# A change to a kernel

A Trainium2 kernel in raw Bass. Each change is traced through the code before it is run; then its result is given, and at the end why.

## The inputs

From the reference program:

~~~python
kernel_name = 'mk_prb_d1_jaxref_r4_6372e9'
_drawn_inputs = setup_inputs
def setup_inputs(seed: int=0):
    np.random.seed(seed)
    _w = jnp.asarray
    def _L0_attn_setup():
        import jax, jax.numpy as jnp
        import numpy as np
        EMBED_DIM = 256
        NUM_HEADS = 16
        HEAD_DIM = EMBED_DIM // NUM_HEADS
        NUM_FEATS = 64
        YAT_EPS = 0.1
        BATCH = 4
        SEQ = 1024
        def _spherical_features(x, projection):
            x_norm = x / (jnp.linalg.norm(x, axis=-1, keepdims=True) + 1e-08)
            proj = jnp.einsum('bhsd,hfd->bhsf', x_norm, projection)
            return jax.nn.relu(proj) + YAT_EPS
        key = jax.random.key(seed)
        ks = jax.random.split(key, 6)
        s = 1.0 / np.sqrt(EMBED_DIM)
        return {'x': jax.random.normal(ks[0], (BATCH, SEQ, EMBED_DIM), jnp.float32), 'Wq': jax.random.normal(ks[1], (EMBED_DIM, EMBED_DIM), jnp.float32) * s, 'bq': jnp.zeros((EMBED_DIM,), jnp.float32), 'Wk': jax.random.normal(ks[2], (EMBED_DIM, EMBED_DIM), jnp.float32) * s, 'bk': jnp.zeros((EMBED_DIM,), jnp.float32), 'Wv': jax.random.normal(ks[3], (EMBED_DIM, EMBED_DIM), jnp.float32) * s, 'bv': jnp.zeros((EMBED_DIM,), jnp.float32), 'Wo': jax.random.normal(ks[4], (EMBED_DIM, EMBED_DIM), jnp.float32) * s, 'bo': jnp.zeros((EMBED_DIM,), jnp.float32), 'projection': jax.random.normal(ks[5], (NUM_HEADS, NUM_FEATS, HEAD_DIM), jnp.float32)}
    _L0_attn_in = _L0_attn_setup()
    def _L0_ffn_setup():
        import jax, jax.numpy as jnp
        import numpy as np
        NUM_EXPERTS = 8
        TOP_K = 2
        CAP_RATIO = 1.25
        INIT_STD = 0.02
        key = jax.random.key(seed)
        k1, k2, k3, k4 = jax.random.split(key, 4)
        B, T, H, F = (4, 512, 256, 1024)
        x = jax.random.normal(k1, (B, T, H), jnp.float32)
        router_w = jax.random.normal(k2, (NUM_EXPERTS, H), jnp.float32) * INIT_STD
        w1 = jax.random.normal(k3, (NUM_EXPERTS, H, F), jnp.float32) * INIT_STD
        w2 = jax.random.normal(k4, (NUM_EXPERTS, F, H), jnp.float32) * INIT_STD
        return {'x': x, 'router_w': router_w, 'w1': w1, 'w2': w2}
    _L0_ffn_in = _L0_ffn_setup()
    _d = {'L0_attn_x': _L0_attn_in['x'], 'L0_attn_Wq': _L0_attn_in['Wq'], 'L0_attn_bq': _L0_attn_in['bq'], 'L0_attn_Wk': _L0_attn_in['Wk'], 'L0_attn_bk': _L0_attn_in['bk'], 'L0_attn_Wv': _L0_attn_in['Wv'], 'L0_attn_bv': _L0_attn_in['bv'], 'L0_attn_Wo': _L0_attn_in['Wo'], 'L0_attn_bo': _L0_attn_in['bo'], 'L0_attn_projection': _L0_attn_in['projection'], 'L0_ffn_router_w': _L0_ffn_in['router_w'], 'L0_ffn_w1': _L0_ffn_in['w1'], 'L0_ffn_w2': _L0_ffn_in['w2']}
    _x0 = _d['L0_attn_x']
    _d['L0_attn_x'] = jax.random.normal(jax.random.fold_in(jax.random.key(seed), 1), (8, 1024, 256), dtype=_x0.dtype)
    del _x0
    return _d
def setup_inputs(seed=0):
    import zlib
    import numpy as np
    out = dict(_drawn_inputs(seed))
    spreads = {'L0_attn_bq': (0.0, 0.8),
     'L0_attn_bk': (0.0, 0.8),
     'L0_attn_bv': (0.0, 0.1),
     'L0_attn_bo': (0.0, 0.1)}
    factors = {'L0_attn_Wq': 5.889, 'L0_attn_Wk': 5.289, 'L0_attn_Wv': 2.89, 'L0_attn_projection': 8.0}
    for name, (base, spread) in spreads.items():
        noise = np.random.default_rng([zlib.crc32(name.encode()), seed]).standard_normal(out[name].shape)
        drawn = base * np.exp(spread * noise) if base else spread * noise
        out[name] = jnp.asarray(drawn.astype(out[name].dtype))
    for name, factor in factors.items():
        out[name] = (out[name] * factor).astype(out[name].dtype)
    return out
~~~

## The kernel

This version passes the check below. Parts that the changes do not touch are left out, as marked.

~~~python
from contextlib import ExitStack
import concourse.bass as bass
from concourse import mybir
P = 128
B, S, D = 8, 1024, 256
H, HD, F = 16, 16, 64
E, TOPK, FF = 8, 2, 1024
N = B * S
CAP = int(1.25 * N * TOPK / E) + 1
NT = S // P
HT = NT // 2
HS = HT * P
KC = D // P
PAIRS = H // 2
KVW = 2 * (HD + 1)
WCOLS = 3 * D + E
TS = 256
PT = N * TOPK // TS
MT = (N * TOPK + E * (P - 1)) // P - PT
assert MT - PT >= E - 1
RROWS = -(-CAP // TS) * TS
TRASH = E * RROWS
DUMP = TRASH + TS
META_ROWS = DUMP + N * TOPK
GRP = 8
XR = 4
HALVES = 6
XT = 4
NG = -(-MT // GRP)
LASTG = MT - (NG - 1) * GRP
assert LASTG >= 5 and NG > 2 and XR == XT
def blocks(t):
    return 2 if t < PT else 1
def done(t):
    return sum(blocks(k) for k in range(t))
def ring(t):
    return 16 * sum(blocks(k) for k in range(t % XR, t + 1, XR))
W_SCALE = 16.0
R_SCALE = 256.0
H_SCALE = 64.0
P_SCALE = 1.0 / 16.0
EPSF = 0.1 * P_SCALE
MAGIC = 1597463007.0
F32, F16, I32, U32 = mybir.dt.float32, mybir.dt.float16, mybir.dt.int32, mybir.dt.uint32
ALU = mybir.AluOpType
ACT = mybir.ActivationFunctionType
AX = mybir.AxisListType
PASSES = ((0, 0), (0, 1), (1, 0))
LANES = ((0, 1), (2, 3))
def prep(*names):
    return [("prep", n) for n in names]
def attn(*names):
    return [("attn", n) for n in names]
BODY = (attn("vsum", "kvT") + prep("xT0", "xT1") + attn("rank", "cn", "ab0", "ab1", "ab2", "ab3")
        + prep("xT2", "xT3") + attn("ab4", "ab5", "ab6", "ab7") + prep("v0", "v1", "nrm0", "v2", "v3", "nrmT0") + attn("oT0", "oT1")
        + attn("out0", "out1", "oT2", "oT3") + prep("nrm1", "v4", "v5", "nrmT1") + attn("out2", "out3")
        + prep("v6", "v7"))
PREP = [u for u in BODY if u[0] == "prep"]
ATTN = [u for u in BODY if u[0] == "attn"]
TAIL = [w for u in ATTN for w in (attn("tab") if u[1] == "ab3" else []) + [u]]
PER = {"prep": len(PREP), "attn": len(ATTN)}
SMALL_BANKS = 3
SIDE = ("kvT", "cn", "nrm0", "nrmT0", "out0", "nrm1", "nrmT1")
BIG_BANKS = 4
ACT_READS = {"xT0", "xT1", "xT2", "xT3", "oT0", "oT1", "oT2", "oT3", "nrm0", "nrm1", "vsum", "cn"} | {f"v{t}" for t in range(NT)}
QK_USES, FEAT_USES, QF_USES = 2 * 4, 2 * NT + 2 * PAIRS, 2 * PAIRS
def reader(name):
    return "act" if name in ACT_READS else "dve"
def uses(part, b):
    return PREP if part == "prep" else TAIL if b == B - 1 else ATTN
def reads(use, b):
    def same(part):
        return [u for u in part if reader(u[1]) == reader(use[1])]
    return b * len(same(PREP if use[0] == "prep" else ATTN)) + same(uses(use[0], b)).index(use) + 1
SEQ = ([(u[0], u[1], 0) for u in PREP]
       + [(u[0], u[1], b + (u[0] == "prep")) for b in range(B - 1) for u in BODY]
       + [(u[0], u[1], B - 1) for u in TAIL])
RINGS = {side: [u for u in SEQ if (u[1] in SIDE) == side] for side in (False, True)}
SLOT = {use: n for ring in RINGS.values() for n, use in enumerate(ring)}
def small_use(use, b):
    side = use[1] in SIDE
    n, depth = SLOT[(use[0], use[1], b)], 1 if side else SMALL_BANKS
    return SMALL_BANKS if side else n % SMALL_BANKS, RINGS[side][n - depth] if n >= depth else None
class Chain:
    def __init__(self, sem, per):
        self.sem, self.per = sem, per
    def start(self, eng, b):
        self.eng, self.base, self.n = eng, b * self.per, 0
    def step(self, ins):
        self.n += 1
        ins.then_inc(self.sem, 1)
    def wait(self):
        self.eng.wait_ge(self.sem, self.base + self.n)
    def link(self, ins):
        self.step(ins)
        self.wait()
    def end(self):
        assert self.n == self.per, (self.n, self.per)
def moe_attention(nc, x, Wq, bq, Wk, bk, Wv, bv, Wo, bo, proj_t, router_t, w1, w2, out):
    xrows = x.rearrange("b s d -> (b s) d")
    orows = out.rearrange("b s d -> (b s) d")
    xs = nc.dram_tensor("xn_split", [N + P, 2 * D], F16, kind="Internal").ap()
    meta = nc.dram_tensor("slot_table", [META_ROWS, 2], I32, kind="Internal").ap()
    with ExitStack() as ctx:
        def sb(name, shape, dt):
            return ctx.enter_context(nc.sbuf_tensor(name, shape, dt))
        def sem(name):
            return ctx.enter_context(nc.semaphore(name))
        bank = [ctx.enter_context(nc.psum_tensor(f"bank{i}", [P, 512], F32)) for i in range(8)]
# ... lines 110 to 134 left out
        AREA = 177792
        EXPERT = 4 * 2 * 1024
# ... lines 137 to 207 left out
        slot_i = view([2, NT], I32)
        rec = view([2, NT, 2], I32)
        tb = v32.rearrange("p a b -> p (a b)")
        vtmp = rq.rearrange("p a b c -> p (a b c)").bitcast(F32)[:, 0:4 * D].rearrange("p (t n) -> p t n", t=4)
# ... lines 212 to 246 left out
        xn_ready = sem("xn_ready")
        xs_stored = [sem(f"xs_stored{i}") for i in range(2)]
        prep_filled, attn_filled = sem("prep_filled"), sem("attn_filled")
        prep_read, attn_read = sem("prep_read"), sem("attn_read")
        prep_taken, attn_taken = sem("prep_taken"), sem("attn_taken")
        filled = {"prep": prep_filled, "attn": attn_filled}
        read = {("prep", "dve"): prep_read, ("attn", "dve"): attn_read, ("prep", "act"): prep_taken, ("attn", "act"): attn_taken}
        qk_filled = sem("qk_filled")
        qk_high = sem("qk_high")
        qk_squared = sem("qk_squared")
        qk_split = sem("qk_split")
        vp_ready = sem("vp_ready")
        vsum_ready = sem("vsum_ready")
        feat_filled = sem("feat_filled")
        feat_relu = sem("feat_relu")
        qf_split = sem("qf_split")
        kv_tile_done = sem("kv_tile_done")
        kvt_copied = sem("kvt_copied")
        kvf_ready = sem("kvf_ready")
        kv_split = sem("kv_split")
        masks_ready = sem("masks_ready")
        gate_in, gate_exp = sem("gate_in"), sem("gate_exp")
        slots_ready = sem("slots_ready")
        table_cleared = sem("table_cleared")
        meta_stored = sem("meta_stored")
        o_ready, o_high = sem("o_ready"), sem("o_high")
        o_split = sem("o_split")
        out_stored = [sem(f"out_stored{i}") for i in range(2)]
        w_in = [sem(f"w_in{i}") for i in range(4)]
        w_hi, w_lo = sem("w_hi"), sem("w_lo")
        dve_prep, dve_attn, dve_table = sem("dve_prep"), sem("dve_attn"), sem("dve_table")
        tab_found = sem("tab_found")
        meta_in = sem("meta_in")
        rows_in = [sem(f"rows_in{i}") for i in range(XR)]
        rows_turned = [sem(f"rows_turned{i}") for i in range(XT)]
        mh_filled, mh_silu = sem("mh_filled"), sem("mh_silu")
        mh_split = sem("mh_split")
        mh_step = sem("mh_step")
        my_filled, my_read = sem("my_filled"), sem("my_read")
        added = sem("added")
        block = ctx.enter_context(nc.Block())
        def small_ap(phase, part, name, b, eng=None):
            i, before = small_use((part, name), b)
            if eng is not None and before is not None:
                use = before[0:2]
                eng.wait_ge(read[use[0], reader(use[1])], reads(use, before[2]))
            return small[i]
        def nth(part, name, b):
            return b * PER[part] + uses(part, b).index((part, name)) + 1
        def wait_read(eng, part, name, b, wait=None):
            (wait or (lambda e, s_, v_: e.wait_ge(s_, v_)))(eng, read[part, reader(name)], reads((part, name), b))
        def x_in(b, half):
            return x_half[(2 * b + half) % HALVES]
        def f16(a):
            return a[:, :].bitcast(F16)
        def rows(ap, first, count):
            return ap[bass.ds(first, count), :]
        def hold(eng, s, value):
            eng.wait_ge(s, value)
# ... lines 306 to 308 left out
        def w_load(sp, e, c):
# ... lines 310 to 313 left out
            else:
                src = w2_rows[bass.ds(e * FF + (c - 2) * 4 * P, 4 * P), :].rearrange("(c p) d -> p c d", p=P)
                dst = raw.rearrange("p (c d) -> p c d", c=4)
            if e == 0 and c >= 2 or e == 1 and c < 2:
                hold(sp, w_lo, e * 4 + c - 1)
            elif e > 1:
                hold(sp, w_lo, e * 4 + c - 3)
            sp.dma_start(dst, src).then_inc(w_in[c % 2 if e == 0 else c], 16)
        def x_load(sp, b, half):
            src = xrows[b * S + half * HS:b * S + half * HS + HS, :].rearrange("(t p) d -> p t d", p=P)
            n = 2 * b + half - HALVES
            if n >= 0:
                wait_read(sp, "attn", f"out{2 * (n % 2) + 1}", n // 2)
            if b > 0:
                sp.wait_ge(x_loaded[half], b * 16)
            sp.dma_start(x_in(b, half), src).then_inc(x_loaded[half], 16)
        def xs_store(sp, b, half):
            dst = xs[bass.ds(b * S + half * HS, HS), :].rearrange("(t p) n -> p t n", p=P)
            hold(sp, xl_split, b * 2 + half + 1)
            sp.dma_start(dst, xhl[half].rearrange("p t h n -> p t (h n)")).then_inc(xs_stored[half], 16)
        def out_store(sp, b, k):
            dst = orows[bass.ds(b * S + k * 2 * P, 2 * P), :].rearrange("(t p) d -> p t d", p=P)
            wait_read(sp, "attn", f"out{k}", b, hold)
            sp.dma_start(dst, osb[k % 2]).then_inc(out_stored[k % 2], 16)
        def sp_turn(sp, b, phase, x_next=True):
            body = phase == "body"
            if body and x_next:
                x_load(sp, b + 2, 0)
                x_load(sp, b + 2, 1)
# ... lines 343 to 351 left out
        def rows_turn(sp, t):
            sp.wait_ge(rows_in[t % XR], ring(t))
            if t >= XT:
                sp.wait_ge(mh_filled, (t - XT) * 4 + 4)
            for a in range(blocks(t)):
                sp.dma_start_transpose(moe_xT[t % XT][:, :, a * P:(a + 1) * P], xg[:, t % XR, a, :]).then_inc(rows_turned[t % XT], 16)
# ... lines 358 to 395 left out
        def w_high(act, e, c):
            raw = c % 2 if e == 0 else c
            hold(act, w_in[raw], (c // 2 + 1 if e == 0 else e + 2 if c < 2 else e) * 16)
            nc.scalar.activation(we_parts[:, e, c, 0, :], w_raw[raw], ACT.Copy, scale=R_SCALE).then_inc(w_hi, 1)
        def qk_read_half(act, b, half, n0=0, n1=4):
            for n in range(n0, n1):
                side, m = n // 2, n % 2
                act.wait_ge(qk_filled, b * QK_USES + half * 4 + n + 1)
                nc.scalar.activation(sq[:, side, m, :], big[n][:, :], ACT.Square,
                                     bias=bqk_w[:, side, m:m + 1]).then_inc(qk_squared, 1)
                nc.scalar.activation((q_hl, k_hl)[side][half][:, m, 0, :], big[n][:, :], ACT.Identity,
                                     bias=bqk_w[:, side, m:m + 1]).then_inc(qk_high, 1)
        def k_relu(act, b, g):
            for j in range(4):
                n = g * 4 + j
                act.wait_ge(feat_filled, b * FEAT_USES + n + 1)
                if j == 0 and g >= 2:
                    act.wait_ge(kv_tile_done, b * NT + 2 * (g - 1))
                nc.scalar.activation(rk[g % 2][:, :, :, j * P:(j + 1) * P],
                                     big[j][:, :].rearrange("p (t m f) -> p t m f", t=2, m=KC), ACT.Relu).then_inc(feat_relu, 1)
        def q_relu(act, b, half, p0, p1):
            for p_ in range(p0, p1):
                n = 2 * NT + half * PAIRS + p_
                act.wait_ge(feat_filled, b * FEAT_USES + n + 1)
                nc.scalar.activation(rq[:, p_, 0, :], big[n % BIG_BANKS][:, :], ACT.Relu).then_inc(feat_relu, 1)
        def take(act, phase, part, name, b):
            act.wait_ge(filled[part], nth(part, name, b))
            return small_ap(phase, part, name, b)
        def xn_high(act, b, half, first=False):
            if not first:
                hold(act, xs_stored[half], b * 16)
            act.wait_ge(xn_ready, b * 2 + half + 1)
            nc.scalar.copy(xhl[half][:, :, 0, :], xn[:, half]).then_inc(xn_split, 1)
        def xT_copy(act, phase, b, half):
            for j in range(2):
                src = f16(take(act, phase, "prep", f"xT{2 * half + j}", b)).rearrange("p (t c q) -> p c t q", t=2, c=4)
                dst = xT[half].rearrange("p c (t q) -> p c t q", q=P)[:, :, 2 * j:2 * j + 2, :]
                nc.scalar.copy(dst, src).then_inc(prep_taken, 1)
        def v_copy(act, phase, b, t):
            nc.scalar.copy(v32[:, t, :], take(act, phase, "prep", f"v{t}", b)[:, 0:D + E]).then_inc(prep_taken, 1)
        def squares_copy(act, phase, b, half):
            nc.scalar.copy(nT, take(act, phase, "prep", f"nrm{half}", b)[:, :]).then_inc(prep_taken, 1)
        def resid_rows(act, b, half):
            act.wait_ge(resid_scales, b * 2 + 2)
            x_rows = x_in(b, half)
            for t in range(HT):
                n = half * HT + t
                ins = nc.scalar.activation(x_rows[:, t, :], x_rows[:, t, :], ACT.Identity, bias=shift[:, b % 2, n:n + 1],
                                           scale=grow[:, b % 2, n:n + 1])
            ins.then_inc(resid_ready, 1)
        def o_hi(act, b, half):
            act.wait_ge(o_ready, b * 2 + half + 1)
            if half == 1:
                act.wait_ge(attn_filled, nth("attn", "oT1", b))
            nc.scalar.copy(o_hl.rearrange("p t l (h d) -> p l t h d", h=H)[:, 0], nd[half][:, :, :, 0:HD]).then_inc(o_high, 1)
        def oT_copy(act, phase, b, half):
            for j in range(2):
                src = f16(take(act, phase, "attn", f"oT{2 * half + j}", b)).rearrange("p (t c q) -> p t c q", t=2, c=4)
                nc.scalar.copy(oT[:, 2 * j:2 * j + 2], src).then_inc(attn_taken, 1)
        def act_turn(act, b, phase):
# ... lines 456 to 471 left out
            nc.scalar.copy(cn_b.rearrange("p h d -> p (h d)"), take(act, phase, "attn", "cn", b)[:, 0:H * (HD + 1)]) \
                .then_inc(attn_taken, 1)
            act.wait_ge(attn_filled, nth("attn", f"ab{HT - 1}", b))
            q_relu(act, b, 1, 0, PAIRS)
            if body:
# ... lines 477 to 505 left out
        def silu(act, t, u, first):
            for j in range(4):
                act.wait_ge(mh_filled, t * 4 + j + 1)
                if not first:
                    act.wait_ge(mh_split, t * 4 + j - 3)
                n = 2 * blocks(t) * P
                nc.scalar.activation(h32[j].rearrange("p a b -> p (a b)")[:, 0:n], big[j][:, 0:n], ACT.Silu,
                                     scale=1.0 / R_SCALE).then_inc(mh_silu, 1)
        def y_scale(act, t, u, first):
            act.wait_ge(my_filled, t + 1)
            if not first:
                act.wait_ge(added, 16 * done(t - 1))
            yb = bank[6 + u % 2]
            for a in range(blocks(t)):
                nc.scalar.activation(y_sb[u % 2][:, a, :], yb[:, a * D:(a + 1) * D], ACT.Copy,
                                     scale=mt[:, u % GRP, a, 1:2].bitcast(F32)).then_inc(my_read, 1)
# ... lines 522 to 554 left out
            def group(g, first=False, last=False):
                for u in range(LASTG if last else GRP):
                    silu(act, g * GRP + u, u, first and u == 0)
                    if g * GRP + u < 4 * (E - 1):
                        w_high(act, (g * GRP + u) // 4 + 1, u % 4)
                    if not (first and u == 0):
                        y_scale(act, g * GRP + u - 1, u - 1 + GRP, first and u <= 2)
# ... lines 562 to 566 left out
        def qk_project(pe, b, half, first):
            for n in range(4):
                t = half * 4 + n
                side, m = n // 2, n % 2
                if half == 1:
                    pe.wait_ge(qk_split, b * QK_USES + n + 1)
                elif not first:
                    pe.wait_ge(qf_split, (b - 1) * QF_USES + 12 + n + 1)
                if n == 0:
                    wait_read(pe, "prep", f"xT{2 * half + 1}", b)
                for i, (wl, xl) in enumerate(PASSES):
                    for k in range(KC):
                        c0 = side * D + m * P
                        mm = nc.tensor.matmul(big[n][:, :], w_hl[:, wl, k, c0:c0 + P], xT[half][:, xl * KC + k, :],
                                              start=(i == 0 and k == 0), stop=(i == 2 and k == KC - 1))
                mm.then_inc(qk_filled, 1)
        def x_transpose(pe, phase, b, half):
            pe.wait_ge(xl_split, b * 2 + half + 1)
            for j in range(2):
                dst = f16(small_ap(phase, "prep", f"xT{2 * half + j}", b, pe)).rearrange("p (t c q) -> p t c q", t=2, c=4)
                if j == 0:
                    pe.wait_ge(xn_split, b * 2 + half + 1)
                for tl in range(2):
                    for hl in range(2):
                        for k in range(KC):
                            mm = nc.tensor.transpose(dst[:, tl, hl * KC + k, :],
                                                     xhl[half][:, 2 * j + tl, hl, k * P:(k + 1) * P], ident16[:, :])
                mm.then_inc(prep_filled, 1)
        def v_project(pe, phase, b, t):
            half, tl = t // HT, t % HT
            dst = small_ap(phase, "prep", f"v{t}", b, pe)
            if tl == 0:
                wait_read(pe, "prep", f"xT{2 * half + 1}", b)
            for i, (xl, wl) in enumerate(PASSES):
                for k in range(KC):
                    mm = nc.tensor.matmul(dst[:, 0:D + E], xT[half][:, xl * KC + k, tl * P:(tl + 1) * P],
                                          w_hl[:, wl, k, 2 * D:], start=(i == 0 and k == 0), stop=(i == 2 and k == KC - 1))
            mm.then_inc(prep_filled, 1)
        def square_sums(pe, phase, b, half):
            dst = small_ap(phase, "prep", f"nrm{half}", b, pe)
            pe.wait_ge(qk_squared, b * QK_USES + half * 4 + 4)
            for g in range(4):
                mm = nc.tensor.matmul(dst[32 * g:32 * g + 32, :], hsel[:, :], sq[:, g // 2, g % 2, :], start=True, stop=True)
            mm.then_inc(prep_filled, 1)
        def square_turn(pe, phase, b, half):
            dst = small_ap(phase, "prep", f"nrmT{half}", b, pe)
            for t in range(HT):
                mm = nc.tensor.transpose(dst[:, t * P:(t + 1) * P], nT[:, t * P:(t + 1) * P], ident32[:, :])
            mm.then_inc(prep_filled, 1)
        def k_features(pe, b, g):
            if g % 2 == 0:
                pe.wait_ge(qk_split, b * QK_USES + g // 2 * 4 + 4)
            for lanes in LANES:
                for j in lanes:
                    n = g * 4 + j
                    if g == 0:
                        pe.wait_ge(qk_split, b * QK_USES + 4 + n + 1)
                    else:
                        pe.wait_ge(feat_relu, b * FEAT_USES + n - BIG_BANKS + 1)
# ... lines 626 to 636 left out
        def bias_project(pe):
            wait_read(pe, "prep", "nrmT1", 0)
            for i, (bl, wl) in enumerate(PASSES):
                for m in range(KC):
                    mm = nc.tensor.matmul(kvbank[0:1, 0:D], bv_hl[:, bl, m:m + 1], wo_hl[:, wl, m, :],
                                          start=(i == 0 and m == 0), stop=(i == 2 and m == KC - 1))
            mm.then_inc(bias_through, 1)
        def kv_sum(pe, b, t):
# ... lines 645 to 651 left out
            for m in range(KC):
                for s in range(2):
                    for j in range(4):
                        h = 8 * m + 2 * j + s
                        c = 2 * m + s
                        mm = nc.tensor.matmul(kvbank[32 * j:32 * j + 32, c * F:(c + 1) * F], vp[:, t, h, :],
                                              rk[t // 2 % 2][:, t % 2, m, (2 * j + s) * F:(2 * j + s + 1) * F],
                                              start=(t == 0 and c == 0), stop=(t == NT - 1), skip_group_check=True)
            mm.then_inc(kv_tile_done, 1)
        def q_features(pe, b, half, m):
            for lanes in LANES:
                for j in lanes:
                    n = 2 * NT + half * PAIRS + m * 4 + j
                    if half == 0 and m == 0:
                        pe.wait_ge(feat_relu, b * FEAT_USES + n - BIG_BANKS + 1)
                    else:
# ... lines 668 to 675 left out
        def attend(pe, phase, b, t):
            half, tl = t // HT, t % HT
            dst = small_ap(phase, "attn", f"ab{t}", b, pe)
            if tl == 0:
                pe.wait_ge(qf_split, b * QF_USES + (half + 1) * PAIRS)
                pe.wait_ge(kv_split, b + 1)
            for p_ in range(PAIRS):
                for i, (rl, kl) in enumerate(PASSES):
                    mm = nc.tensor.matmul(dst[:, p_ * KVW:(p_ + 1) * KVW], rq[:, p_, rl, tl * P:(tl + 1) * P],
                                          kv_hl[:, kl, p_, :], start=(i == 0), stop=(i == 2))
            mm.then_inc(attn_filled, 1)
        def o_transpose(pe, phase, b, half):
            for j in range(2):
                dst = f16(small_ap(phase, "attn", f"oT{2 * half + j}", b, pe)).rearrange("p (t c q) -> p t c q", t=2, c=4)
                if j == 0:
                    pe.wait_ge(o_split, b * 2 + half + 1)
                for tl in range(2):
                    for hl in range(2):
                        for m in range(KC):
                            mm = nc.tensor.transpose(dst[:, tl, hl * KC + m, :],
                                                     o_hl[:, 2 * j + tl, hl, m * P:(m + 1) * P], ident16[:, :])
                mm.then_inc(attn_filled, 1)
        def o_project(pe, phase, b, half):
            for j in range(2):
                dst = small_ap(phase, "attn", f"out{2 * half + j}", b, pe)
                wait_read(pe, "attn", f"oT{2 * half + j}", b)
                if b == 0 and half == 0 and j == 0:
                    pe.wait_ge(bias_placed, 16 * 4)
                nc.tensor.matmul(dst[:, :], r_ones[0:2, :], bo_two[0:2, :], start=True, stop=False)
                for tl in range(2):
                    for i, (ol, wl) in enumerate(PASSES):
                        for m in range(KC):
                            mm = nc.tensor.matmul(dst[:, tl * D:(tl + 1) * D], oT[:, 2 * j + tl, ol * KC + m, :],
                                                  wo_hl[:, wl, m, :], start=False,
                                              stop=(tl == 1 and i == 2 and m == KC - 1))
                mm.then_inc(attn_filled, 1)
        def count_ranks(pe, phase, b):
            dst = small_ap(phase, "attn", "rank", b, pe)
            pe.wait_ge(masks_ready, b + 1)
            m16f = m16.rearrange("p t e -> p (t e)")
            nc.tensor.matmul(dst[:, 0:(NT + 1) * E], tri[:, :], m16f, start=True, stop=False, skip_group_check=True)
            for s in range(1, NT + 1):
                mm = nc.tensor.matmul(dst[:, s * E:(NT + 1) * E], ones16[:, :], m16f[:, 0:(NT + 1 - s) * E],
                                      start=False, stop=(s == NT), skip_group_check=True)
            mm.then_inc(attn_filled, 1)
        def table_turn(pe, phase, b):
            dst = small_ap(phase, "attn", "tab", b, pe)
            pe.wait_ge(tab_found, 1)
            for k in range(2):
                mm = nc.tensor.transpose(dst[0:1, k * P:(k + 1) * P], tab_col[:, k:k + 1], ident32[:, :])
            mm.then_inc(attn_filled, 1)
        def pe_turn(pe, b, phase):
            body = phase == "body"
# ... lines 729 to 738 left out
            nc.tensor.matmul(dst[:, 0:H * (HD + 1)], cfeat[:, :], vsum.rearrange("p h d -> p (h d)"),
                             start=True, stop=True).then_inc(attn_filled, 1)
            dst = small_ap(phase, "attn", "kvT", b, pe)
            pe.wait_ge(kvt_copied, b + 1)
            for m in range(KC):
                mm = nc.tensor.transpose(dst[:, m * P:(m + 1) * P], kvt[:, m * P:(m + 1) * P], ident32[:, :])
            mm.then_inc(attn_filled, 1)
            if body:
                x_transpose(pe, phase, b + 1, 0)
# ... lines 748 to 751 left out
            nc.tensor.matmul(dst[:, 0:PAIRS * KVW], cfeat[:, :], kvf.rearrange("p a c -> p (a c)"),
                             start=True, stop=True).then_inc(attn_filled, 1)
            for t in range(HT - 1):
                attend(pe, phase, b, t)
# ... lines 756 to 790 left out
        def hidden(pe, t, u, first):
# ... lines 792 to 795 left out
            for j in range(4):
                if not first:
                    pe.wait_ge(mh_silu, t * 4 + j - 3)
                for i2 in range(2):
                    c = 2 * j + i2
                    for i, (wl, xl) in enumerate(PASSES):
                        for k in range(KC):
                            mm = nc.tensor.matmul(
                                big[j][:, i2 * n:(i2 + 1) * n],
                                we[:, bass.ds(e * EXPERT + (k * 2048 + wl * 1024 + c * P), P)],
                                moe_xT[t % XT][:, xl * KC + k, 0:n], start=(i == 0 and k == 0), stop=(i == 2 and k == KC - 1))
                mm.then_inc(mh_filled, 1)
            return e
        def expert_out(pe, t, u, first, e):
# ... lines 810 to 813 left out
            for a in range(blocks(t)):
                for c in range(FF // P):
                    for i, (hl, wl) in enumerate(PASSES):
                        off = (2 + c // 4) * 2048 + wl * 1024 + (c % 4) * D
                        mm = nc.tensor.matmul(yb[:, a * D:(a + 1) * D], hT[u % 2][:, c, hl, a * P:(a + 1) * P],
                                              we[:, bass.ds(e * EXPERT + off, D)],
                                              start=(c == 0 and i == 0), stop=(c == FF // P - 1 and i == 2))
            mm.then_inc(my_filled, 1)
        @block.tensor
        def _(pe):
# ... lines 824 to 851 left out
            def group(g, e, first=False, last=False):
                for u in range(LASTG if last else GRP):
                    t = g * GRP + u
                    e_next = hidden(pe, t, u, first and u == 0)
                    if not (first and u == 0):
                        expert_out(pe, t - 1, u - 1 + GRP, first and u <= 2, e)
                    e = e_next
                return e
# ... lines 860 to 864 left out
        def x_low(pool, b, half):
            hold(pool, xn_split, b * 2 + half + 1)
            nc.gpsimd.tensor_tensor(xhl[half][:, :, 1, :], xn[:, half], xhl[half][:, :, 0, :], ALU.subtract).then_inc(xl_split, 1)
        def v_total(pool, b):
            wait_read(pool, "prep", "v7", b, hold)
            nc.gpsimd.tensor_tensor(vtmp, v32[:, 0:4, 0:D], v32[:, 4:8, 0:D], ALU.add).then_inc(pool_prep, 1)
            hold(pool, pool_prep, b * 2 + 1)
            nc.gpsimd.tensor_tensor(vtmp[:, 0:2, :], vtmp[:, 0:2, :], vtmp[:, 2:4, :], ALU.add).then_inc(pool_prep, 1)
            hold(pool, pool_prep, b * 2 + 2)
            nc.gpsimd.tensor_tensor(vsum[:, :, 0:HD], vtmp[:, 0, :].rearrange("p (h d) -> p h d", h=H),
                                    vtmp[:, 1, :].rearrange("p (h d) -> p h d", h=H), ALU.add).then_inc(vsum_ready, 1)
        def norm_refine(pool, b, half):
            g = nc.gpsimd
            steps = [b * 13]
            def link(ins, apart=False):
                ins.then_inc(pool_norm, 1)
                steps[0] += 1
                if apart:
                    hold(pool, pool_norm, steps[0])
                else:
                    pool.wait_ge(pool_norm, steps[0])
            hold(pool, norm_guess, b + 1)
            for _ in range(3):
                link(g.tensor_tensor(nu, nsq, ny, ALU.mult))
                link(g.tensor_tensor(nu, nu, ny, ALU.mult), apart=True)
                link(g.tensor_scalar(nu, nu, -0.5, 1.5, ALU.mult, ALU.add))
                link(g.tensor_tensor(ny, ny, nu, ALU.mult))
            link(g.tensor_tensor(nu, nsq, ny, ALU.mult), apart=True)
            g.tensor_scalar(norm[:, half], nu, 1e-8 * W_SCALE, None, ALU.add).then_inc(norm_ready, 1)
        def scatter(pool, b, phase):
            pool.wait_ge(slots_ready, b + 1)
            for n in range(TOPK * NT):
                k, t = n // NT, n % NT
                if phase == "body" and n == 5:
                    pool.wait_ge(qk_filled, (b + 1) * QK_USES + 5)
                if phase == "body" and n == 10:
                    pool.wait_ge(attn_filled, nth("attn", "out1", b))
                nc.gpsimd.indirect_dma_start(meta, bass.IndirectOffsetOnAxis(slot_i[:, k, t:t + 1], 0),
                                             rec[:, k, t, :], None).then_inc(meta_stored, 16)
        def pool_turn(pool, b, phase):
            if phase == "tail":
                scatter(pool, b, phase)
                return
            for half in range(2):
                x_low(pool, b + 1, half)
            scatter(pool, b, phase)
            norm_refine(pool, b + 1, 1)
            v_total(pool, b + 1)
        @block.gpsimd
        def _(pool):
            g = nc.gpsimd
            ch = Chain(pool_first, 20)
            ch.start(pool, 0)
            ch.step(g.memset(clear, 0))
            ch.step(g.memset(zero_rows, 0.0))
            ch.wait()
            g.memset(clear.rearrange("p (a c) -> p a c", c=2)[:, :, 0:1], N).then_inc(slots_cleared, 1)
            ch.step(g.memset(ident16[:, :], 0.0))
            ch.step(g.memset(ident32[:, :], 0.0))
            ch.step(g.memset(tri[:, :], 1.0))
            ch.step(g.memset(ones16[:, :], 1.0))
            ch.step(g.memset(r_ones, R_SCALE))
            ch.step(g.memset(cfeat[:, :], EPSF))
# ... lines 928 to 932 left out
                                        pattern=[[-1, P]], channel_multiplier=1))
            ch.step(g.affine_select(out=tri[:, :], in_=tri[:, :], compare_op=ALU.is_gt, fill=0.0, base=0,
                                    pattern=[[1, P]], channel_multiplier=-1))
            ch.link(g.affine_select(out=hsel[:, :], in_=hsel[:, :], compare_op=ALU.is_ge, fill=0.0, base=0,
                                    pattern=[[-HD, 32]], channel_multiplier=1))
            ch.link(g.affine_select(out=hsel[:, :], in_=hsel[:, :], compare_op=ALU.is_ge, fill=0.0, base=HD - 1,
                                    pattern=[[HD, 32]], channel_multiplier=-1))
            ch.step(g.iota(iota_i[:, :], pattern=[[1, 32]], base=0, channel_multiplier=0))
            ch.step(g.iota(tok_i, pattern=[[P, NT]], base=0, channel_multiplier=1))
            ch.step(g.iota(dump_i, pattern=[[1, TOPK], [P * TOPK, NT]], base=DUMP, channel_multiplier=TOPK))
            ch.step(g.memset(vp, 0.0))
            ch.link(g.memset(kvf, 0.0))
            assert ch.n == ch.per, ch.n
            for half in range(2):
                x_low(pool, 0, half)
            norm_refine(pool, 0, 1)
            v_total(pool, 0)
            pool.wait_ge(table_cleared, 16)
            pool_turn(pool, 0, "body")
            for b in range(1, B - 1):
                pool_turn(pool, b, "body")
            pool_turn(pool, B - 1, "tail")
            wait_read(pool, "attn", "tab", B - 1)
            pool.wait_ge(kv_tile_done, B * NT)
            pool.wait_ge(meta_stored, 16 * TOPK * NT * B)
            pool.wait_ge(zero_stored, 16)
            for n in range(2):
                pool.wait_ge(xs_stored[n], 16 * B)
            last_row = pool.to_reg(N - 1)
            def meta_load(t, u):
                row = pool.value_load(tab[0:1, 1, bass.ds(t, 1)], min_val=0, max_val=TRASH)
                src = meta[bass.ds(row, blocks(t) * P), :].rearrange("(a p) c -> p a c", p=P)
                pool.dma_start(mt[:, u % GRP, 0:blocks(t), :], src).then_inc(meta_in, 16)
            def gather(t, u):
                if t >= XR:
                    pool.wait_ge(rows_turned[t % XT], ring(t - XR))
                if t >= 4:
                    hold(pool, meta_in, t * 16 + 16)
                for a in range(blocks(t)):
                    nc.gpsimd.indirect_dma_start(xg[:, t % XR, a, :], None, xs,
                                                 bass.IndirectOffsetOnAxis(mt[:, u % GRP, a, 0:1], 0)).then_inc(rows_in[t % XR], 16)
            def add_out(t, u):
                hold(pool, my_read, done(t + 1))
                for a in range(blocks(t)):
                    nc.gpsimd.indirect_dma_start(orows, bass.IndirectOffsetOnAxis(mt[:, u % GRP, a, 0:1], 0),
                                                 y_sb[u % 2][:, a, :], None, bounds_check=last_row, oob_is_err=False,
                                                 compute_op=ALU.add).then_inc(added, 16)
            def group(g, first=False, last=False):
                for u in range(LASTG if last else GRP):
                    t = g * GRP + u
                    if not (last and u >= LASTG - 3):
                        gather(t + 3, u + 3)
                    if not (first and u == 0):
                        hold(pool, added, 16 * done(t))
                    if not (last and u >= LASTG - 4):
                        meta_load(t + 4, u + 4)
                    if first and u == 0:
                        for n in range(2):
                            pool.wait_ge(out_stored[n], 16 * 2 * B)
# ... lines 992 to 1003 left out
        def rsqrt_guess(ch, y, a, u, ready=None):
            ch.link(v.tensor_scalar(u.bitcast(I32), a.bitcast(I32), 1, None, ALU.arith_shift_right))
            ins = v.tensor_scalar(y.bitcast(I32), u.bitcast(I32), -1.0, MAGIC, ALU.mult, ALU.add)
            if ready is None:
                ch.link(ins)
            else:
                ins.then_inc(ready, 1)
        def rsqrt(ch, y, a, u):
            rsqrt_guess(ch, y, a, u)
            for _ in range(3):
                ch.link(v.tensor_tensor(u, a, y, ALU.mult))
                ch.link(v.scalar_tensor_tensor(u, u, -0.5, y, ALU.mult, ALU.mult))
                ch.link(v.scalar_tensor_tensor(y, u, 1.5, y, ALU.add, ALU.mult))
        chp, cha = Chain(dve_prep, 0), Chain(dve_attn, 0)
        def row_sums(dve, b):
            for half in range(2):
                hold(dve, x_loaded[half], (b + 1) * 16)
            for t in range(NT):
                chp.step(v.bn_stats(bn[:, t, :], x_in(b, t // HT)[:, t % HT, :]))
            chp.wait()
            for t in range(NT):
                chp.step(v.bn_aggr(mv[:, t, :], bn[:, t, :]))
        def row_factors(dve, b):
            chp.wait()
            chp.link(v.tensor_scalar(va, mv[:, :, 1], 1e-5, None, ALU.add))
            if b > 1:
                dve.wait_ge(resid_ready, b * 2 - 2)
            rsqrt(chp, vy, va, vu)
            v.tensor_scalar(grow[:, b % 2], vy, 1.0, None, ALU.add).then_inc(resid_scales, 1)
            v.scalar_tensor_tensor(shift[:, b % 2], mv[:, :, 0], -1.0, vy, ALU.mult, ALU.mult).then_inc(resid_scales, 1)
        def normalise_rows(dve, b, half, first=False):
            if not first:
                dve.wait_ge(xl_split, b * 2 + half - 1)
            for t in range(HT):
                n = half * HT + t
                ins = v.tensor_scalar(xn[:, half, t, :], x_in(b, half)[:, t, :], mv[:, n, 0:1], vy[:, n:n + 1],
                                      ALU.subtract, ALU.mult)
                if t < HT - 1:
                    chp.step(ins)
            ins.then_inc(xn_ready, 1)
        def drain(dve, phase, part, name, b):
            dve.wait_ge(filled[part], nth(part, name, b))
            return small_ap(phase, part, name, b)
        def w_low(dve, e, c):
            dve.wait_ge(w_hi, e * 4 + c + 1)
            v.scalar_tensor_tensor(we_parts[:, e, c, 1, :], w_raw[c % 2 if e == 0 else c], R_SCALE, we_parts[:, e, c, 0, :],
                                   ALU.mult, ALU.subtract).then_inc(w_lo, 1)
        def qk_halves(dve, b, half, n0=0, n1=4):
            for n in range(n0, n1):
                side, m = n // 2, n % 2
                dst = (q_hl, k_hl)[side][half]
                dve.wait_ge(qk_high, b * QK_USES + half * 4 + n + 1)
                v.scalar_tensor_tensor(dst[:, m, 1, :], big[n][:, :], bqk_w[:, side, m:m + 1], dst[:, m, 0, :],
                                       ALU.add, ALU.subtract).then_inc(qk_split, 1)
# ... lines 1058 to 1072 left out
        def v_over_norm(dve, b, half, ch):
            ts = slice(half * HT, (half + 1) * HT)
            wait_read(dve, "prep", f"v{half * 4 + 3}", b)
            dst = vp[:, ts]
            rnf = rn.rearrange("p t g e -> p t (g e)").unsqueeze(3)
            if half == 1:
                dve.wait_ge(norm_ready, b + 1)
            ch.link(v.reciprocal(rn, norm[:, half, :, 2:4, :]))
            ch.step(v.tensor_copy(dst[:, :, :, HD:HD + 1], rnf))
            v.tensor_tensor(dst[:, :, :, 0:HD], v32[:, ts, 0:D].rearrange("p t (h d) -> p t h d", d=HD),
                            rnf.broadcast_to([P, HT, H, HD]), ALU.mult).then_inc(vp_ready, 1)
        def choose(dve, b):
# ... lines 1085 to 1092 left out
            cha.wait()
            cha.link(v.tensor_copy(ix, mi[:, :, 0:TOPK].rearrange("p t k -> p k t")))
            cha.link(v.tensor_tensor(oh.rearrange("p k t e -> p (k t) e"),
                                     ix.rearrange("p k t -> p (k t)").unsqueeze(2).broadcast_to([P, TOPK * NT, E]),
                                     iota_e[:, :].unsqueeze(1).broadcast_to([P, TOPK * NT, E]), ALU.is_equal))
            v.tensor_tensor(m16[:, 0:NT, :], oh[:, 0], oh[:, 1], ALU.add).then_inc(masks_ready, 1)
        def place_read(dve, phase, b):
            src = drain(dve, phase, "attn", "rank", b)
            cha.step(v.tensor_tensor(rank, src[:, 0:NT * E].rearrange("p (t e) -> p t e", e=E),
                                     carry[:, :].unsqueeze(1).broadcast_to([P, NT, E]), ALU.add))
            cha.wait()
            v.tensor_tensor(carry[:, :], src[:, NT * E:(NT + 1) * E], carry[:, :], ALU.add).then_inc(attn_read, 1)
        def place(dve, b, first):
            cha.link(v.tensor_tensor(rsel, oh, rank.unsqueeze(1).broadcast_to([P, TOPK, NT, E]), ALU.mult))
            cha.link(v.tensor_reduce(rpos, rsel, AX.X, ALU.add))
            cha.step(v.tensor_scalar(keep, rpos, float(CAP), None, ALU.is_lt))
            cha.link(v.scalar_tensor_tensor(slot, ix, float(RROWS), rpos, ALU.mult, ALU.add))
            cha.link(v.tensor_tensor(slot, slot, dump_f[:, :, :], ALU.subtract))
            cha.link(v.tensor_tensor(slot, slot, keep, ALU.mult))
            cha.link(v.tensor_tensor(slot, slot, dump_f[:, :, :], ALU.add))
            dve.wait_ge(gate_exp, b + 1)
            cha.link(v.tensor_scalar(gate[:, 1, :], eg, 1.0, None, ALU.add))
            cha.link(v.reciprocal(gate[:, 0, :], gate[:, 1, :]))
            cha.link(v.tensor_scalar(gate[:, 0, :], gate[:, 0, :], 1.0 / (H_SCALE * R_SCALE), None, ALU.mult))
            cha.link(v.tensor_tensor(gate[:, 1, :], gate[:, 0, :], eg, ALU.mult))
            if not first:
                dve.wait_ge(meta_stored, b * 16 * TOPK * NT)
            cha.step(v.tensor_copy(rec[:, :, :, 0], tok_f[:, :].unsqueeze(1).broadcast_to([P, TOPK, NT])))
            cha.step(v.tensor_copy(rec[:, :, :, 1].bitcast(F32), gate))
            cha.link(v.tensor_copy(slot_i, slot))
            cha.step(v.tensor_scalar(tok_f[:, :], tok_f[:, :], float(S), None, ALU.add))
            v.tensor_scalar(dump_f[:, :, :], dump_f[:, :, :], float(S * TOPK), None, ALU.add).then_inc(slots_ready, 1)
        def kv_build(dve, phase, b):
            src = drain(dve, phase, "attn", "kvT", b)[:, 0:256].rearrange("p (a c) -> p a c", c=32)
            wait_read(dve, "attn", "vsum", b)
            csv = cs_b.rearrange("p (a s) d -> p a s d", s=2)
            rows_ = [slice(s * 64, s * 64 + 64) for s in range(2)]
            cha.step(v.tensor_tensor(kvf[rows_[0], :, 0:HD + 1], src[rows_[0], :, 0:HD + 1], csv[rows_[0], :, 0, :], ALU.add))
            v.tensor_tensor(kvf[rows_[1], :, HD + 1:], src[rows_[1], :, 0:HD + 1], csv[rows_[1], :, 1, :], ALU.add) \
                .then_inc(attn_read, 1)
            wait_read(dve, "attn", "kvT", b)
            v.tensor_copy(kv_hl[:, 0], kvf).then_inc(kvf_ready, 1)
            dve.wait_ge(kvf_ready, b + 1)
            v.tensor_tensor(kv_hl[:, 1], kvf, kv_hl[:, 0], ALU.subtract).then_inc(kv_split, 1)
        def q_low(dve, b, half, p0, p1):
            for p_ in range(p0, p1):
                n = 2 * NT + half * PAIRS + p_
                dve.wait_ge(feat_relu, b * FEAT_USES + n + 1)
                v.scalar_tensor_tensor(rq[:, p_, 1, :], big[n % BIG_BANKS][:, :], 0.0, rq[:, p_, 0, :],
                                       ALU.max, ALU.subtract).then_inc(qf_split, 1)
        def constant_part(dve, b, half):
            wait_read(dve, "attn", "cn", b)
            if b > 0:
                dve.wait_ge(o_split, b * 2 - 1 + half)
            for t in range(HT):
                ins = v.tensor_tensor(nd[half][:, t], norm[:, half, t, 0:2, :].rearrange("p g e -> p (g e)").unsqueeze(2)
                                      .broadcast_to([P, H, HD + 1]), cn_b, ALU.mult)
                cha.step(ins)
            cha.wait()
        def attend_drain(dve, phase, b, t):
            src = drain(dve, phase, "attn", f"ab{t}", b)[:, 0:H * (HD + 1)].rearrange("p (h d) -> p h d", h=H)
            v.tensor_tensor(nd[t // HT][:, t % HT], src, nd[t // HT][:, t % HT], ALU.add).then_inc(attn_read, 1)
        def normalise(dve, b, half):
            wait_read(dve, "attn", f"ab{half * 4 + 3}", b)
            nq = norm[:, half, :, 0:2, :].rearrange("p t g e -> p t (g e)")
            cha.link(v.scalar_tensor_tensor(dn, nq, 1e-6 * P_SCALE * P_SCALE, nd[half][:, :, :, HD], ALU.mult, ALU.max))
            cha.link(v.reciprocal(dn, dn))
            ndv = nd[half].rearrange("p t h d -> p (t h) d")[:, :, 0:HD]
            v.tensor_tensor(ndv, ndv, dn.rearrange("p t h -> p (t h)").unsqueeze(2).broadcast_to([P, HT * H, HD]),
                            ALU.mult).then_inc(o_ready, 1)
        def o_low(dve, b, half):
            dve.wait_ge(o_high, b * 2 + half + 1)
            ohv = o_hl.rearrange("p t l (h d) -> p l t h d", h=H)
            v.tensor_tensor(ohv[:, 1], nd[half][:, :, :, 0:HD], ohv[:, 0], ALU.subtract).then_inc(o_split, 1)
        def out_drain(dve, phase, b, half, first):
            for j in range(2):
                k = 2 * half + j
                src = drain(dve, phase, "attn", f"out{k}", b)[:, :].rearrange("p (t d) -> p t d", t=2)
                if half == 1:
                    dve.wait_ge(out_stored[k % 2], b * 32 + 16)
                elif not first:
                    dve.wait_ge(out_stored[k % 2], b * 32)
                dve.wait_ge(resid_ready, b * 2 + half + 1)
                v.scalar_tensor_tensor(osb[k % 2], src, 1.0 / (R_SCALE * W_SCALE), x_in(b, half)[:, 2 * j:2 * j + 2, :], ALU.mult, ALU.add) \
                    .then_inc(attn_read, 1)
        def dve_turn(dve, b, phase, first=False):
# ... lines 1179 to 1229 left out
        def tile_table(dve):
            K = RROWS // TS
            G = 2 * E
# ... lines 1233 to 1235 left out
            def take(*shape):
                n = 1
                for k in shape:
                    n *= k
                a = tb[:, at[0]:at[0] + n]
                at[0] += n
                if len(shape) == 2:
                    a = a.rearrange("p (a b) -> p a b", a=shape[0])
                return a
            def down(a, n):
                return a.unsqueeze(1).broadcast_to([P, n, a.shape[1]])
            def across(a, n):
                return a.unsqueeze(2).broadcast_to([P, a.shape[1], n])
# ... lines 1249 to 1283 left out
        def table_read(dve, phase, b):
            src = drain(dve, phase, "attn", "tab", b)[0:1, 0:2 * P].rearrange("p (k t) -> p k t", k=2)
            v.tensor_copy(tab[:, :, :], src[:, :, 0:MT]).then_inc(attn_read, 1)
        def hidden_split(dve, t, u):
            for j in range(4):
                dve.wait_ge(mh_silu, t * 4 + j + 1)
                n = blocks(t) * P
                h = h32[j].rearrange("p a b -> p (a b)")[:, 0:2 * n].rearrange("p (a b) -> p a b", a=2)
                hi, lo = (hT[u % 2][:, 2 * j:2 * j + 2, part, 0:n] for part in range(2))
                v.tensor_scalar(hi, h, H_SCALE, None, ALU.mult).then_inc(mh_step, 1)
                dve.wait_ge(mh_step, t * 4 + j + 1)
                v.scalar_tensor_tensor(lo, h, H_SCALE, hi,
                                       ALU.mult, ALU.subtract).then_inc(mh_split, 1)
# ... lines 1297 to 1355 left out
            def group(g, last=False):
                for u in range(LASTG if last else GRP):
                    t = g * GRP + u
                    hidden_split(dve, t, u)
                    if t < 4 * (E - 1):
                        w_low(dve, t // 4 + 1, t % 4)
# ... lines 1362 to 1367 left out
def kernel(**inputs):
# ... lines 1369 to 1381 left out
    for name, value in layout.items():
        a = _np.ascontiguousarray(value)
        arrays[f"in_{name}_dram"] = a
        args.append(nc.dram_tensor(f"in_{name}_dram", a.shape, _mybir.dt.from_np(a.dtype), kind="ExternalInput").ap())
    args.append(nc.dram_tensor("out_0_dram", (B, S, D), _mybir.dt.float32, kind="ExternalOutput").ap())
# ... lines 1387 to 1390 left out
~~~

## The check

Each version is built for the chip and then run in the instruction-level simulator with its race detector on. The run must end, and the outputs must be finite and agree with the reference within bounds. A version can fail by a data race, a semaphore race, a deadlock, NaN or inf, wrong values, a read of memory that it has not written, or a refusal by the build. The simulator fills memory that was never written with NaN and refuses most reads of bytes that still belong to an earlier tile.

## Change 1, to the kernel above

~~~diff
--- before.py
+++ after.py
@@ -895,10 +895,8 @@
             pool.wait_ge(slots_ready, b + 1)
             for n in range(TOPK * NT):
                 k, t = n // NT, n % NT
-                if phase == "body" and n == 5:
-                    pool.wait_ge(qk_filled, (b + 1) * QK_USES + 5)
-                if phase == "body" and n == 10:
-                    pool.wait_ge(attn_filled, nth("attn", "out1", b))
+                if n > 1:
+                    pool.wait_ge(meta_stored, 16 * (b * TOPK * NT + n - 1))
                 nc.gpsimd.indirect_dma_start(meta, bass.IndirectOffsetOnAxis(slot_i[:, k, t:t + 1], 0),
                                              rec[:, k, t, :], None).then_inc(meta_stored, 16)
         def pool_turn(pool, b, phase):
~~~

### Trace

1. The diff has one hunk, in `scatter` on the gpsimd queue.
   - Removed: the body-phase wait at n == 5, `qk_filled >= (b + 1) * QK_USES + 5`.
   - Removed: the body-phase wait at n == 10, on `attn_filled` for `out1` of batch b.
   - Added: for every n > 1, in both phases, `pool.wait_ge(meta_stored, 16 * (b * TOPK * NT + n - 1))`.
   - Buffers near it are `meta`, `slot_i` and `rec`. No shape, bank or index changes.

2. Removed waits: did either one order memory? The scatter reads `slot_i` and `rec`. These are written by DVE in `place` before `slots_ready`, and `pool.wait_ge(slots_ready, b + 1)` stays. The DMA destination is DRAM `meta`, which neither PE event touches.

3. Do later pool instructions lean on the removed waits? `norm_refine(pool, b + 1, 1)` starts with `hold(pool, norm_guess, b + 2)`. `v_total(pool, b + 1)` writes `vtmp`, which lies over `rq`, and writes `vsum`. It first holds on the read of `v7` of batch b+1. In `BODY`, `v7` is the last unit, after `out1`, `out3` and every `ab`. Matmuls complete in program order, so a read of `v7` implies that the attends over `rq` and the matmul over `vsum` are past. That wait is stronger than the removed `out1` wait. The bodies of `norms`, `pe_turn` and `act_turn` are partly left out, but the printed order gives no dependence on the removed lines.

4. Can the added wait hang? For b = 0:
   - n = 2: 2 DMAs issued, up to 32 counts, threshold 16.
   - n = 16: 256 counts issued, threshold 240.
   - n = 31: 496 counts issued, threshold 480.

   For b = 7, n = 31 the threshold is 16 * (224 + 30) = 4064, with 4080 issued. Every threshold lies 16 below what is already issued. The DMAs need nothing from later pool instructions, so this is reachable every time and makes no cycle.

5. Batch boundary: is the base `16 * b * 32` exact? For b > 0, DVE runs `dve.wait_ge(meta_stored, b * 16 * TOPK * NT)` in `place` before rewriting `rec`, and only then raises `slots_ready` to b + 1. The pool waits for that, so all 32 * b earlier DMAs have landed before n = 0 of batch b. The base closes at 512 * b, and only this batch's DMAs are in question.

6. Which increments meet the added wait? At b = 0, n = 2, DMA 0 and DMA 1 are both in flight, with no wait before either beyond `slots_ready`. Both carry `.then_inc(meta_stored, 16)`. The wait asks for 16 out of a possible 32. DMA 0's sixteen increments satisfy it. So do DMA 1's, or eight of each. The Trainium skill's DMA page says a DMA's engines finish independently, that nothing orders DMAs across the engines, and that with two in flight on one semaphore a partial threshold can pass before the earlier one has landed. Both being on the pool queue does not order their completion.

7. Does a later trip repair this? At n = 3 the threshold is 32 with 48 issued, and DMAs 0, 1 and 2 may each still be partly outstanding, since the earlier wait identified none of them. At n = 16 the threshold is 240 of 256. At n = 31 it is 480 of 496. Each wait leaves one DMA's worth of slack and fixes no particular DMA. The same holds in each batch from 512 * b, so there are 30 ambiguous waits per batch.

8. Was the shared semaphore safe before? Its other waits are `b * 16 * TOPK * NT` in `place` and `16 * TOPK * NT * B` before the table loads. Each equals everything issued up to that point, so every increment is needed. The neighbouring streams follow that shape as well: `x_load` waits for `b * 16` before the next increment of `x_loaded[half]`, and `add_out`'s stream is held at `16 * done(t)`. The added waits are the first printed ones below the issued total.

9. Does the ambiguity corrupt data? DMA n reads its own `rec` and `slot_i` columns, ready since `slots_ready`, and does not consume what DMA n - 2 wrote. The full-count waits still guard the rewrite of `rec` and the later reads of `meta`. So values should stay right, with no memory race arising from this wait. The fault lies in the semaphore alone.

10. Weighing: the removed waits close, memory ordering is intact, and no hang appears. What remains is the threshold one DMA below the total on a semaphore shared by unordered DMAs, first met at b = 0, n = 2. It is structural and does not depend on timing. The forecast is a semaphore race; the residual chance of a pass is that the detector treats completions of one software queue as ordered.

Verdict before the run: it fails with a semaphore race (chance of passing: 12 in 100).

### Result

The version failed with a semaphore race.

~~~text
SemaphoreRace: Pool (I-38970) waits for semaphore $149 meta_stored >= 16, which can be met by Pool (I-38964) (incremented it to 16) and also by Pool (I-38967) (incremented it to 32): on hardware the wait may pass after either.
~~~

## Trying a fix

Step 6 found it: at b = 0, n = 2, Pool I-38970 waits for meta_stored >= 16, while the two scatters issued before it, I-38964 and I-38967, bring it to 16 and 32 unordered. A repair must wait for every increment issued, after each pair.

~~~diff
--- before.py
+++ after.py
@@ -896,6 +896,6 @@
             for n in range(TOPK * NT):
                 k, t = n // NT, n % NT
-                if n > 1:
-                    pool.wait_ge(meta_stored, 16 * (b * TOPK * NT + n - 1))
+                if n > 0 and n % 2 == 0:
+                    pool.wait_ge(meta_stored, 16 * (b * TOPK * NT + n))
                 nc.gpsimd.indirect_dma_start(meta, bass.IndirectOffsetOnAxis(slot_i[:, k, t:t + 1], 0),
                                              rec[:, k, t, :], None).then_inc(meta_stored, 16)
~~~

At even n the threshold equals all increments issued: 32 at b = 0, n = 2, and 4064 at b = 7, n = 30. Later scatters come after the wait, so none can stand in, and at most two stay in flight. The last pair of a batch is still covered by the full waits in `place` and before the table loads. No cycle arises. What remains is a dependence in left-out lines on the two removed PE waits, which looks unlikely. Chance of passing: 90 in 100.

The patched version passed the check.

The run confirms the repair in the simulator; it was not run on a chip. The patch cures the fault. It gives up part of the rolling overlap, since each even n drains both earlier DMAs. "must wait for every increment issued" is too narrow: one semaphore per in-flight slot would also do. "4064 at b = 7, n = 30" is false: TOPK * NT is 16, so the last wait is 2016 at n = 14.

## Why change 1 failed

The deciding rule is on the Trainium skill's DMA page: a DMA's engines finish independently, so with two DMAs in flight on one semaphore a partial count can pass early. Before the change `meta_stored` was waited on, in the printed lines, only at full batch totals.

The ambiguous wait can pass early on a chip, but no printed access relies on it, so wrong data is not expected there (not run).

The trace in hindsight. The forecast was right, and step 6 decided it. The numbers in steps 4, 5 and 7 that rest on 32 DMAs per batch are false. NT is S // P = 8, so TOPK * NT is 16 and n ends at 15; there is no n = 16 or n = 31. At b = 7, n = 15 the threshold is 16 * (112 + 14) = 2016 against 2032 issued. The base of a batch is 256 * b, after 16 * b earlier DMAs, and there are 14 ambiguous waits per batch. The gap of 16 below the issued total holds all the same, so the forecast stands.

Step 8's "the first printed ones below the issued total" is not established: `y_scale` waits on `added` at `16 * done(t - 1)`, and the placement of `add_out` is left out. Step 3 rests partly on the left-out bodies of `pe_turn`, `norms` and `act_turn`. The patched version also lacks both removed waits, so that doubt is settled in the simulator. Step 10's doubt about a single software queue is settled: the checker treats the two completions as unordered.

To carry over. When a throttle wait is added to a stream of DMAs sharing one semaphore, compare its threshold with everything that can already be in flight on that semaphore. If it is smaller and nothing orders the completions, wait for the full issued count or give each in-flight slot its own semaphore.
